# A change to a kernel

A Trainium2 kernel in raw Bass. Each change is traced through the code before it is run; then its result is given, and at the end why.

## The inputs

The reference program's inputs, by name, type and shape:

~~~text
L0_attn_x: float32 [16, 256, 128]
L0_attn_W_qkv: float32 [384, 128]
L0_attn_W_out: float32 [128, 128]
L0_ffn_centroids: float32 [16, 128]
L0_ffn_expert_biases: float32 [16]
L0_ffn_Wr: float32 [16, 128, 128]
L0_ffn_br: float32 [16, 128]
L0_ffn_Ws: float32 [2, 128, 128]
L0_ffn_bs: float32 [2, 128]
L1_attn_ln_gamma: float32 [128]
L1_attn_ln_beta: float32 [128]
L1_attn_w_qkv: float32 [128, 3072]
L1_attn_w_out: float32 [1024, 128]
L1_ffn_w1_w: float32 [512, 128]
L1_ffn_w1_s: float32 [512]
L1_ffn_w2_w: float32 [512, 128]
L1_ffn_w2_s: float32 [512]
L1_ffn_h1_w: float32 [512, 512]
L1_ffn_h1_s: float32 [512]
L1_ffn_h2_w: float32 [512, 512]
L1_ffn_h2_s: float32 [512]
L1_ffn_w3_w: float32 [128, 512]
L1_ffn_w3_s: float32 [128]
~~~

## The kernel

This version passes the check below. Parts that the changes do not touch are left out, as marked.

~~~python
import concourse.bass as bass
from concourse import mybir
from contextlib import ExitStack
def block_kernel(nc, x, w, const, out):
    F32 = mybir.dt.float32
    F32R = mybir.dt.float32r
    U32 = mybir.dt.uint32
    ALU = mybir.AluOpType
    ACT = mybir.ActivationFunctionType
    AX = mybir.AxisListType
    P = 128
    SEQS, LEN, E = x.shape
    T = LEN // P
    EPS = 1e-5
    LA_GROUPS, LA_PER_GROUP, LA_D = 4, 4, 8
# ... lines 16 to 18 left out
    HEADS, D = 16, 64
    PAIRS = HEADS // 2
    INNER = HEADS * D
    BLK = 512
    BLOCKS = 3 * INNER // BLK
    HALF = D // 2
    QUAD = P // HALF
    QUADS = HEADS // QUAD
    HID_T = 512 // P
    LAYERS = 4
    CHUNKS = 4
    CHUNK = SEQS * T // CHUNKS
    LA, MOE, SA, FFN = range(LAYERS)
    ctx = ExitStack()
    with ctx:
        def sb(name, shape, dt=F32):
            return ctx.enter_context(nc.sbuf_tensor(name, shape, dt))
        def sem(name):
            return ctx.enter_context(nc.semaphore(name))
# ... lines 38 to 45 left out
        yn = sb("yn", [P, T, E])
        xa = sb("xa", [P, T, E])
        xn = sb("xn", [P, T, E])
# ... lines 49 to 56 left out
        ysb = sb("ysb", [P, T, E])
        la_qkv = sb("la_qkv", [P, 3 * E])
        la_out = sb("la_out", [P, E])
# ... lines 60 to 62 left out
        br = sb("br", [P, E])
        WsT = sb("WsT", [P, 2, E])
        Wsh = sb("Wsh", [P, E])
# ... lines 66 to 69 left out
        w_out = sb("w_out", [P, PAIRS, E])
        wF = sb("wF", [P, (2 + 2 * HID_T) * HID_T * P])
        w1T, w2T = wF[:, 0:HID_T * P], wF[:, HID_T * P:2 * HID_T * P]
        h1T, h2T = (wF[:, (2 + k * HID_T) * HID_T * P:(2 + (k + 1) * HID_T) * HID_T * P]
                    .rearrange("p (k o) -> p k o", k=HID_T) for k in range(2))
        w3T = sb("w3T", [P, HID_T, E])
        fs = sb("fs", [P, 4, HID_T])
        s1h = sb("s1h", [P, HID_T])
        s12 = sb("s12", [P, HID_T])
        s3 = sb("s3", [P, E])
        first_set, second_set, third_set = ExitStack(), ExitStack(), ExitStack()
        def carver(work, size):
            top = [0]
            def carve(*shape):
                n = 1
                for s in shape:
                    n *= s
                a = work[:, top[0]:top[0] + n]
                top[0] += n
                assert top[0] <= size
                names = "abcde"[:len(shape)]
                if len(shape) > 1:
                    a = a.rearrange(f"p ({' '.join(names)}) -> p {' '.join(names)}",
                                    **{c: s for c, s in zip(names, shape)})
                return a
            return carve
        MOE_WORK, LA_WORK = 3400, 12288
        WrT = first_set.enter_context(nc.sbuf_tensor("WrT", [P, EXPERTS * E], F32))
        moe_work = first_set.enter_context(nc.sbuf_tensor("moe_work", [P, MOE_WORK], F32))
        sel = first_set.enter_context(nc.sbuf_tensor("sel", [P, EXPERTS, P], F32R))
        gT = first_set.enter_context(nc.sbuf_tensor("gT", [P, 2, LEN], F32R))
        br_hi = first_set.enter_context(nc.sbuf_tensor("br_hi", [P, E], F32R))
        br_lo = first_set.enter_context(nc.sbuf_tensor("br_lo", [P, E], F32R))
        la_work = first_set.enter_context(nc.sbuf_tensor("la_work", [P, LA_WORK], F32))
        CHECK = wF.shape[1] // SEQS
        cube = first_set.enter_context(nc.sbuf_tensor("cube", [P, 2, CHECK], F32))
        w_qkv = first_set.enter_context(nc.sbuf_tensor("w_qkv", [P, 3 * INNER], F32))
        first_set.close()
        SECOND = (2 * (2 * PAIRS * LEN + T * INNER) + 3 * QUAD * T * LEN + 2 * PAIRS * LEN + 4 * BLK
                  + 3 * HEADS * T)
        MOE_END = EXPERTS * E + MOE_WORK + EXPERTS * P + 2 * LEN + 2 * E
        assert SECOND >= MOE_END + LA_WORK + 2 * CHECK + 3 * INNER
        work2 = second_set.enter_context(nc.sbuf_tensor("work2", [P, SECOND], F32))
        w_hi = second_set.enter_context(nc.sbuf_tensor("w_hi", [P, 3 * INNER], F32R))
        w_lo = second_set.enter_context(nc.sbuf_tensor("w_lo", [P, 3 * INNER], F32R))
# ... lines 115 to 131 stand in the diff
            for k, (x_, y_) in enumerate(products):
                ins = nc.tensor.matmul(out, x_, y_, start=start and k == 0, stop=stop and k == len(products) - 1)
            return ins
        bank = [ctx.enter_context(nc.psum_tensor(f"bank{b}", [P, BLK], F32)) for b in range(8)]
        Y = bank[0]
        Yt = Y[:, 0:T * E].rearrange("p (t e) -> p t e", t=T)
        NT = Y[:, 256:256 + LEN]
        s_x = [sem(f"s_x{c}") for c in range(CHUNKS)]
        s_ident, s_const = sem("s_ident"), sem("s_const")
        s_w = [sem(f"s_w{l}") for l in range(LAYERS)]
# ... lines 142 to 147 left out
        y_ready = [sem(f"y_ready{l}") for l in range(LAYERS)]
# ... lines 149 to 154 left out
        n_xnT = [None, *(sem(f"n_xnT{r}") for r in range(1, 5))]
# ... lines 156 to 166 left out
        def i_is(i, *ns):
            return isinstance(i, int) and i in ns
        class Chain:
# ... lines 170 to 180 left out
            def end(self):
                assert self.k == self.n, (self.k, self.n)
# ... lines 183 to 200 left out
        def norm_vector(dve, r, ch, y_of, y_count=1, fine=False):
# ... lines 202 to 209 left out
            def post_stats(i, p):
                dve.wait_ge(y_ready[r - 1], (i + 1) * y_count)
# ... lines 212 to 248 left out
            pieces = [*with_aggregate(post_stats), post_apply]
# ... lines 250 to 267 left out
        def norm_tensor(pe, r, i, NT=NT):
            pe.wait_ge(n_xn[r], i + 1)
            pe.wait_ge(n_xnT[r], reached(i))
            for t in range(T):
                ins = nc.tensor.transpose(NT[:, t * P:(t + 1) * P], xn[:, t, :], ident[:, :])
            ins.then_inc(n_tp[r], 1)
        def norm_scalar(act, r, i, NT=NT):
            act.wait_ge(n_tp[r], i + 1)
            if r == 2:
                ins = nc.scalar.activation(seq_cols(XnT, i), NT, ACT.Identity, bias=gb[:, 1:2], scale=gb[:, 0:1])
            else:
                ins = nc.scalar.activation(seq_cols(XnT, i), NT, ACT.Copy)
            ins.then_inc(n_xnT[r], 1)
        def pool_xT(pool, l, i, p):
            last_use, per_seq = ((a_v, 1), (b_sh, 1))[l]
            pool.wait_ge(last_use, reached(per_seq * (i - 1)))
            if l == MOE and i_is(i, 0, 1):
                pool.wait_ge(a_v, SEQS)
                pool.wait_ge(n_xnT[1], i + 1)
            nc.gpsimd.tensor_copy(xT[:, p, :], seq_cols(XnT, i)).then_inc(x_ready[l], 1)
        carve = carver(la_work, LA_WORK)
# ... lines 289 to 295 left out
        at = at_all.rearrange("p (t g j l) -> p t g j l", t=T, g=LA_GROUPS, j=LA_PER_GROUP)
# ... lines 297 to 324 left out
        def la_v_tensor(pe, i, p):
# ... lines 326 to 328 left out
            pe.wait_ge(n_xnT[1], reached(i - 3))
# ... lines 330 to 379 left out
        def la_mask_pool(pool, i, t):
            wait_apart(pool, a_me, tiles_done(i, t), s_nhalf, 1)
            nc.gpsimd.tensor_tensor(at[:, t, 0, :, :], at[:, t, 0, :, :], tri4, ALU.mult).then_inc(a_ma, 1)
# ... lines 383 to 387 left out
        def la_ktok_scalar(act, i):
            act.wait_ge(a_kt, i + 1)
            act.wait_ge(a_sg, reached(i))
            nc.scalar.activation(ktok, KTB, ACT.Copy).then_inc(a_ktok, 1)
# ... lines 392 to 416 left out
        def la_sums_scalar(act, i, t):
            act.wait_ge(a_nd, tiles_done(i, t))
            act.wait_ge(a_tn, reached(T * i + t))
            nc.scalar.activation(nt, NB[:, :], ACT.Copy).then_inc(a_nt, 1)
# ... lines 421 to 442 left out
        def la_turn_scalar(act, i):
            act.wait_ge(a_ot, i + 1)
            act.wait_ge(y_ready[LA], reached(i))
            nc.scalar.activation(oT, TB[:, 0:LEN], ACT.Copy).then_inc(a_oT, 1)
        def la_out_tensor(pe, i):
# ... lines 448 to 451 left out
            ins.then_inc(y_ready[LA], 1)
# ... lines 453 to 502 left out
        carve = carver(moe_work, MOE_WORK)
# ... lines 504 to 528 left out
        y_ready[MOE] = b_main
# ... lines 530 to 593 left out
        def moe_gates_scalar(act, i, p):
# ... lines 595 to 597 left out
            nc.scalar.activation(gT[:, p, :], RB[:, 256:256 + LEN], ACT.Copy).then_inc(b_gs, 1)
# ... lines 599 to 620 left out
        def moe_far_scalar(act, i, k):
            act.wait_ge(b_gk, XPAIRS * i + k + 1)
            act.wait_ge(b_xgp, reached(far_done(i, k) - 1))
            nc.scalar.activation(gs, XB[k % 4][:, :], ACT.Copy).then_inc(b_ge, 1)
# ... lines 625 to 654 left out
        carve = carver(work2, SECOND)
# ... lines 656 to 667 left out
        SB_, PB, VB, OB = bank[1:5], bank[5:7], bank[7], bank[0]
        UB_ = {"q": PB[0], "k": PB[1], "v": VB}
        TURN_BANKS = (PB[0], VB, PB[0], PB[1])
        c_s, c_max, c_exp, c_rec, c_pn, c_pna, c_t, c_pta, c_ptv, c_v, c_oe, c_y = (
            sem(n) for n in ("c_s", "c_max", "c_exp", "c_rec", "c_pn", "c_pna", "c_t", "c_pta", "c_ptv", "c_v", "c_oe", "c_y"))
        c_whi, c_w, c_xhi, c_x = (sem(n) for n in ("c_whi", "c_w", "c_xhi", "c_x"))
        c_junit = sem("c_junit")
        c_jv = sem("c_jv")
        c_js = sem("c_js")
        c_rope = sem("c_rope")
        UNITS_S, ROPES, VS = 3 * QUADS, 2 * QUADS, QUADS
# ... lines 679 to 691 left out
        def sa_input_pool(pool, i, p):
            pool.wait_ge(n_xnT[2], i + 1)
            pool.wait_ge(c_junit, reached(UNITS_S * (i - 1)))
# ... lines 695 to 701 left out
        def sa_first_wait(pe, a, kind):
            k = 3 * a + KINDS.index(kind) - len(FIRST_BANKS)
            if k >= 0:
                a_, kind_ = k // 3, KINDS[k % 3]
                if kind_ == "v":
                    pe.wait_ge(c_js, a_ + 1)
                else:
                    pe.wait_ge(c_jv, ropes_done(0, a_, kind_))
        def sa_unit_tensor(pe, i, p, a, kind, bank_):
# ... lines 711 to 722 left out
            ins.then_inc(c_junit, 1)
        def sa_rope_vector(dve, i, a, kind, bank_, part):
            ru = 2 * a + "qk".index(kind)
            src = bank_[:, :].rearrange("p (s l) -> p s l", s=2)
            if part == 0:
                dve.wait_ge(c_junit, units_done(i, a, kind))
# ... lines 729 to 745 left out
        def sa_v_scalar(act, i, p, a, bank_):
            act.wait_ge(c_junit, units_done(i, a, "v"))
            t, b = a // 2, a % 2
            nc.scalar.activation(V[:, p, t, b * BLK:(b + 1) * BLK], bank_[:, :], ACT.Copy).then_inc(c_js, 1)
        def sa_scores_tensor(pe, i, p, a):
            n = i * QUADS + a
            pe.wait_ge(c_rope, ropes_done(i, a, "k"))
            pe.wait_ge(c_exp, QUAD * n)
            for t in range(T):
                for s in range(2):
                    for j in range(QUAD):
                        rows = slice(j * HALF, (j + 1) * HALF)
                        ins = nc.tensor.matmul(SB_[j][:, t * LEN:(t + 1) * LEN],
                                               QT[rows, p, a, s * LEN + t * P:s * LEN + (t + 1) * P],
                                               KT[rows, p, a, s * LEN:(s + 1) * LEN], start=(s == 0), stop=(s == 1))
                        if t == T - 1 and s == 1:
                            ins.then_inc(c_s, 1)
        def sa_max_vector(dve, i, a, j):
            n = i * QUADS + a
            dve.wait_ge(c_s, QUAD * n + j + 1)
            nc.vector.tensor_reduce(nmax[:, QUAD * a + j, :], SB_[j][:, :].rearrange("p (t k) -> p t k", t=T),
                                    AX.X, ALU.max, negate=True).then_inc(c_max, 1)
        def sa_exp_scalar(act, i, a, j):
            n, h = i * QUADS + a, QUAD * a + j
            act.wait_ge(c_max, QUAD * n + j + 1)
            act.wait_ge(c_t, reached(QUAD * (n - 2) + j + 1))
# ... lines 772 to 774 left out
            ins.then_inc(c_exp, 1)
        def sa_rec_vector(dve, i, a, k):
            n, h = i * QUADS + a, QUAD * a + 2 * k
            dve.wait_ge(c_exp, QUAD * n + 2 * k + 2)
# ... lines 779 to 784 left out
        def sa_norm_scalar(act, i, a, j):
            n, h = i * QUADS + a, QUAD * a + j
            act.wait_ge(c_rec, 2 * n + j // 2 + 1)
            for t in range(T):
                ins = nc.scalar.activation(pr[:, a % 2, j, t, :], pr[:, a % 2, j, t, :], ACT.Copy,
                                           scale=prec[:, h, t:t + 1])
            ins.then_inc(c_pna, 1)
        def sa_turn_tensor(pe, i, a, j):
            n = i * QUADS + a
            pe.wait_ge(c_pn if j == 0 else c_pna, n + 1 if j == 0 else (QUAD - 1) * n + j)
            more = not i_is(i, SEQS - 1)
            if j == 0:
                if more:
                    pe.wait_ge(c_jv, ropes_done(i + 1, a, "q"))
                else:
                    pe.wait_ge(c_ptv, 2 * (n - 1) + 1)
            elif j == 1:
                if more:
                    pe.wait_ge(c_js, VS * (i + 1) + a + 1)
                else:
                    pe.wait_ge(c_pta, 2 * (n - 1) + 2)
            elif j == 2:
                pe.wait_ge(c_pta, 2 * n + 1)
            else:
                if more:
                    pe.wait_ge(c_jv, ropes_done(i + 1, a, "k"))
                else:
                    pe.wait_ge(c_ptv, 2 * (n - 1) + 2)
            for kt in range(T):
                for t in range(T):
                    ins = nc.tensor.transpose(TURN_BANKS[j][:, kt * LEN + t * P:kt * LEN + (t + 1) * P],
                                              pr[:, a % 2, j, t, kt * P:(kt + 1) * P], ident[:, :])
            ins.then_inc(c_t, 1)
        def sa_turn_scalar(act, i, a, j):
            n = i * QUADS + a
            act.wait_ge(c_t, QUAD * n + j + 1)
            act.wait_ge(c_v, reached(2 * (n - 1) + 1))
            nc.scalar.activation(pT[:, j, :, :], TURN_BANKS[j][:, :].rearrange("p (t q) -> p t q", t=T), ACT.Copy)\
                .then_inc(c_pta, 1)
        def sa_turn_vector(dve, i, a, j):
            n = i * QUADS + a
            dve.wait_ge(c_t, QUAD * n + j + 1)
            dve.wait_ge(c_v, reached(2 * (n - 1) + 2))
            nc.vector.tensor_copy(pT[:, j, :, :], TURN_BANKS[j][:, :].rearrange("p (t q) -> p t q", t=T))\
                .then_inc(c_ptv, 1)
        def sa_pv_tensor(pe, i, p, a, k):
            n = i * QUADS + a
            pe.wait_ge(c_pta if k == 0 else c_ptv, 2 * n + 2)
            if k == 0:
                pe.wait_ge(c_oe, reached(n))
                if a == 0:
                    pe.wait_ge(c_js, VS * (i + 1))
            for kt in range(T):
                for e in range(2):
                    h = QUAD * a + 2 * k + e
                    ins = nc.tensor.matmul(OB[e * D:(e + 1) * D, k * LEN:(k + 1) * LEN], V[:, p, kt, h * D:(h + 1) * D],
                                           pT[:, 2 * k + e, kt, :], start=(kt == 0), stop=(kt == T - 1))
            ins.then_inc(c_v, 1)
        def sa_pv_scalar(act, i, p, a):
            act.wait_ge(c_v, 2 * (i * QUADS + a) + 2)
            nc.scalar.activation(oTs[:, p, 2 * a:2 * a + 2, :], OB[:, :].rearrange("p (q l) -> p q l", q=2), ACT.Copy)\
                .then_inc(c_oe, 1)
        def sa_out_tensor(pe, i, p, t, bank_):
            pe.wait_ge(c_oe, (i + 1) * QUADS)
            for q in range(PAIRS):
                ins = nc.tensor.matmul(bank_[:, 0:E], oTs[:, p, q, t * P:(t + 1) * P], w_out[:, q, :],
                                       start=(q == 0), stop=(q == PAIRS - 1))
            ins.then_inc(c_y, 1)
        def sa_out_scalar(act, i, t, bank_):
            act.wait_ge(c_y, T * i + t + 1)
            if t == 0:
                act.wait_ge(n_yn[3], reached(i))
            nc.scalar.activation(ysb[:, t, :], bank_[:, 0:E], ACT.Copy).then_inc(y_ready[SA], 1)
        SA_FIRST_PIECES = [(a, kind) for a in range(QUADS) for kind in "qk"][:ROUNDS[2] * 2]
        SA_FIRST_ROUNDS = SA_FIRST_PIECES[::2]
# ... lines 860 to 879 stand in the diff
            sem(n) for n in ("d_g", "d_u", "d_tanh", "d_gg", "d_h", "d_m1", "d_a1", "d_m2", "d_a2", "d_y"))
        d_whi, d_w, d_xhi, d_x, d_hhi, d_hs, d_fhi, d_fs = (
            sem(n) for n in ("d_whi", "d_w", "d_xhi", "d_x", "d_hhi", "d_hs", "d_fhi", "d_fs"))
# ... lines 883 to 891 stand in the diff
                dve.wait_ge(d_whi, k + 1)
                nc.vector.tensor_tensor(lo, full, hi, ALU.subtract).then_inc(d_w, 1)
        d_square, d_cube, d_excess, d_checked, d_row, d_count, d_ternary = (
            sem(n) for n in ("d_square", "d_cube", "d_excess", "d_checked", "d_row", "d_count", "d_ternary"))
        def ffn_excess_pool(pool, i, p):
            if i_is(i, 0):
                pool.wait_ge(s_w[FFN], 16 * 7)
# ... lines 899 to 906 left out
            row = excess[:, bass.ds(i, 1)] if not isinstance(i, int) else excess[:, i:i + 1]
            act.wait_ge(d_excess, i + 1)
            nc.scalar.activation(cube[:, p, :], cube[:, p, :], ACT.Abs, accum_out=row).then_inc(d_checked, 1)
        def ffn_row_vector(dve):
            dve.wait_ge(d_checked, SEQS)
# ... lines 912 to 919 stand in the diff
            dve.wait_ge(d_count, 1)
# ... lines 921 to 927 stand in the diff
            nc.vector.tensor_copy(xS[0][:, :], seq_cols(XnT, i)).then_inc(d_xhi, 1)
            dve.wait_ge(d_xhi, i + 1)
            nc.vector.tensor_tensor(xS[1][:, :], seq_cols(XnT, i), xS[0][:, :], ALU.subtract).then_inc(d_x, 1)
        def ffn_split_vector(dve, i, m, full, parts, hi_done, done):
# ... lines 932 to 936 left out
        def ffn_in_tensor(pe, i, short=False):
            pe.wait_ge(d_x, i + 1)
            for m in range(2):
                for banks, wS, done, empty in ((GB, w1S, d_g, d_gg), (UB, w2S, d_u, d_h)):
                    pe.wait_ge(empty, reached(2 * (i - 1) + m + 1))
                    for k in range(2):
                        o = slice((2 * m + k) * P, (2 * m + k + 1) * P)
                        ins = split_product(banks[m][:, k * LEN:(k + 1) * LEN], (wS[0][:, o], wS[1][:, o]),
                                            (xS[0][:, :], xS[1][:, :]), True, True, short)
                    ins.then_inc(done, 1)
        def ffn_in_scalar(act, i):
            for m in range(2):
                act.wait_ge(d_g, 2 * i + m + 1)
                act.wait_ge(d_gg, reached(2 * (i - 1) + m + 1))
                for k in range(2):
                    ob = 2 * m + k
                    ins = nc.scalar.activation(tg[:, m, k, :], GB[m][:, k * LEN:(k + 1) * LEN], ACT.Tanh,
                                               scale=s1h[:, ob:ob + 1])
                ins.then_inc(d_tanh, 1)
        def ffn_in_vector(dve, i):
            for m in range(2):
                dve.wait_ge(d_tanh, 2 * i + m + 1)
                dve.wait_ge(d_h, reached(2 * (i - 1) + m + 1))
                nc.vector.scalar_tensor_tensor(gg[:, m, :, :].rearrange("p k l -> p (k l)"),
                                               tg[:, m, :, :].rearrange("p k l -> p (k l)"), 1.0, GB[m][:, :],
# ... lines 962 to 965 left out
                for k in range(2):
                    ob = 2 * m + k
                    ins = nc.vector.scalar_tensor_tensor(hT[:, ob, :], UB[m][:, k * LEN:(k + 1) * LEN],
                                                         s12[:, ob:ob + 1], gg[:, m, k, :], ALU.mult, ALU.mult)
# ... lines 970 to 973 left out
                ffn_split_vector(dve, i, m, hT, hS, d_hhi, d_hs)
        def ffn_product(pe, src, wS, written, emptied, base, short):
            for m in range(2):
                pe.wait_ge(emptied, reached(base + m + 1))
                for k in range(2):
                    o = slice((2 * m + k) * P, (2 * m + k + 1) * P)
                    for kb in range(HID_T):
                        ins = split_product(HB[m][:, k * LEN:(k + 1) * LEN], (wS[0][:, kb, o], wS[1][:, kb, o]),
                                            (src[0][:, kb, :], src[1][:, kb, :]), kb == 0, kb == HID_T - 1,
                                            short)
                ins.then_inc(written, 1)
        def ffn_out_tensor(pe, i):
            pe.wait_ge(d_a2, 2 * (i + 1))
            pe.wait_ge(y_ready[FFN], reached(i))
            if i_is(i, 0):
                pe.wait_ge(n_xnT[3], SEQS)
            for t in range(T):
                for kb in range(HID_T):
                    ins = nc.tensor.matmul(Yt[:, t, :], f2[:, kb, t * P:(t + 1) * P], w3T[:, kb, :],
                                           start=(kb == 0), stop=(kb == HID_T - 1))
            ins.then_inc(d_y, 1)
        def ffn_out_vector(dve, i, p):
            dve.wait_ge(d_y, i + 1)
            nc.vector.tensor_tensor(yf[:, p, :, :], Yt,
                                    s3[:, :].rearrange("p (o e) -> p o e", o=1).to_broadcast([P, T, E]), ALU.mult)\
                .then_inc(y_ready[FFN], 1)
        block = ctx.enter_context(nc.Block())
        @block.sync
        def _(sp):
# ... lines 1003 to 1012 left out
            sp.dma_start(la_qkv[:, :], w["L0_attn_W_qkv"]).then_inc(s_w[LA], 16)
            sp.dma_start(la_out[:, :], w["L0_attn_W_out"]).then_inc(s_w[LA], 16)
# ... lines 1015 to 1018 left out
            for dst, src in ((centT[:, :], w["L0_ffn_centroids"]), (WrT[:, :], w["L0_ffn_Wr"]),
                             (WsT[:, :, :], w["L0_ffn_Ws"]),
                             (ebias[:, :], w["L0_ffn_expert_biases"].to_broadcast([P, EXPERTS]))):
                sp.dma_start(dst, src).then_inc(s_w[MOE], 16)
            for dst, src in ((gb[:, 0:1], w["L1_attn_ln_gamma"]), (gb[:, 1:2], w["L1_attn_ln_beta"]),
                             (w_qkv[:, :], w["L1_attn_w_qkv"]),
                             (w_out[:, :, :], w["L1_attn_w_out"].rearrange("(q p) e -> p q e", p=P))):
                sp.dma_start(dst, src).then_inc(s_w[SA], 16)
            for dst, src in ((w1T, w["L1_ffn_w1_w"]), (w2T, w["L1_ffn_w2_w"]),
# ... lines 1028 to 1032 left out
                sp.dma_start(dst, src).then_inc(s_w[FFN], 16)
# ... lines 1034 to 1038 left out
        def _(pool):
# ... lines 1040 to 1047 left out
            def la_step(i, p):
# ... lines 1049 to 1058 left out
                if i_is(i, 0, 1):
                    pool.wait_ge(s_w[SA], 16 * 4)
# ... lines 1061 to 1083 left out
            pool.wait_ge(n_xnT[1], SEQS)
# ... lines 1085 to 1102 left out
            for a, kind in FIRST_UNITS:
# ... lines 1104 to 1106 left out
                if (a, kind) in SA_FIRST_ROUNDS:
                    norm_pool(pool, 2, SEQS - 1, SA_FIRST_ROUNDS.index((a, kind)))
            def sa_step(i, p):
                more = not (i_is(i, SEQS - 1))
                for a in range(QUADS):
                    two = behind(i, 2)
                    if a == 0 and two is not None:
                        rstd_pool(pool, 3, two, 0)
                    if a == 1 and two is not None:
                        residual_pool(pool, 3, two)
                    if a == 2 and two is not None:
# ... lines 1118 to 1124 stand in the diff
                        sa_rope_pool(pool, i + 1, 1 - p, a, "k")
            over_sequences(pool, sa_step, 4)
            for i in (SEQS - 2, SEQS - 1):
                for k in range(ROUNDS[3]):
                    norm_pool(pool, 3, i, k)
# ... lines 1130 to 1135 left out
        def _(dve):
            chains = [Chain(dve, v_chain[r], n) for r, n in enumerate(
                (norm_marks(0), norm_marks(1), norm_marks(2), norm_marks(3), norm_marks(4)))]
            def run_piece(r, pieces, k, i, p):
                ch = chains[r]
                if k == 0:
                    ch.begin(i)
                ch.i = i
                pieces[k](i, p)
                if k == len(pieces) - 1:
                    ch.end()
# ... lines 1147 to 1159 left out
            def la_step(i, p):
                more, live = not i_is(i, SEQS - 1, SEQS), not i_is(i, SEQS)
# ... lines 1162 to 1164 left out
                if not i_is(i, 0, 1, 2):
                    run_piece(1, n1, 3, i - LA_TURN_LAG, 1 - p)
# ... lines 1167 to 1169 left out
                if not i_is(i, 0, 1):
                    run_piece(1, n1, 0, i - LA_LAG, p)
                if more:
# ... lines 1173 to 1175 left out
                if not i_is(i, 0, 1):
                    run_piece(1, n1, 1, i - LA_LAG, p)
                if more:
# ... lines 1179 to 1182 left out
                if not i_is(i, 0, 1):
                    run_piece(1, n1, 2, i - LA_LAG, p)
# ... lines 1185 to 1190 left out
            dve.wait_ge(s_w[MOE], 16 * 4)
# ... lines 1192 to 1196 left out
            run_piece(1, n1, 3, SEQS - 2, 0)
# ... lines 1198 to 1200 left out
            for k in range(len(n1)):
                run_piece(1, n1, k, SEQS - 1, 1)
# ... lines 1203 to 1209 left out
            def moe_step(i, p):
                for what, part in MOE_ORDER:
                    if what == "norm" and not i_is(i, 0):
                        run_piece(2, n2, part, i - 1, 1 - p)
# ... lines 1214 to 1221 left out
                    if what == "pair":
# ... lines 1223 to 1228 left out
            for a, kind in FIRST_UNITS:
                if kind == "v":
                    continue
                for part in range(2):
                    sa_rope_vector(dve, 0, a, kind, first_bank(a, kind), part)
                if (a, kind) in SA_FIRST_PIECES:
                    k = SA_FIRST_PIECES.index((a, kind))
# ... lines 1236 to 1241 stand in the diff
                    last = before(i, p, a)
                    more = not i_is(i, SEQS - 1)
                    for j in range(2):
                        sa_max_vector(dve, i, a, j)
                    if last:
                        for j in range(2, 4):
                            sa_turn_vector(dve, last[0], last[2], j)
                    for j in range(2, 4):
                        sa_max_vector(dve, i, a, j)
                    sa_rec_vector(dve, i, a, 0)
                    if more:
                        for part in range(2):
                            sa_rope_vector(dve, i + 1, a, "q", UB_["q"], part)
                    sa_rec_vector(dve, i, a, 1)
# ... lines 1256 to 1263 stand in the diff
                        run_piece(3, n3, k, of, p if back == 2 else 1 - p)
# ... lines 1265 to 1285 stand in the diff
                if more:
                    ffn_input_vector(dve, i + 1)
                for m in range(2):
                    dve.wait_ge(d_a1, 2 * i + m + 1)
# ... lines 1290 to 1295 stand in the diff
                    ffn_out_vector(dve, i - 1, 1 - p)
                    run_piece(4, n4, 0, i - 1, 1 - p)
                    run_piece(4, n4, 1, i - 1, 1 - p)
            over_sequences(dve, ffn_step)
            ffn_out_vector(dve, SEQS - 1, 1)
            for k in range(len(n4)):
                run_piece(4, n4, k, SEQS - 1, 1)
        @block.scalar
        def _(act):
# ... lines 1305 to 1310 left out
            def la_step(i, p):
                more, live = not i_is(i, SEQS - 1, SEQS), not i_is(i, SEQS)
# ... lines 1313 to 1316 left out
                if not i_is(i, 0, 1, 2):
                    norm_scalar(act, 1, i - LA_TURN_LAG, TB[:, 0:LEN])
                if more:
# ... lines 1320 to 1325 left out
                if more:
# ... lines 1327 to 1335 left out
            norm_scalar(act, 1, SEQS - 2, TB[:, 0:LEN])
            moe_gates_scalar(act, 0, 0)
            norm_scalar(act, 1, SEQS - 1, TB[:, 0:LEN])
            act.wait_ge(s_w[SA], 16 * 4)
# ... lines 1340 to 1343 left out
            def moe_step(i, p):
                more = not i_is(i, SEQS - 1, SEQS)
                if not i_is(i, 0, 1):
                    norm_scalar(act, 2, i - 2)
                if more:
# ... lines 1349 to 1353 left out
                if more:
# ... lines 1355 to 1357 left out
            for a in range(QUADS):
                sa_v_scalar(act, 0, 0, a, first_bank(a, "v"))
            norm_scalar(act, 2, SEQS - 1)
            def sa_step(i, p):
                for a in range(QUADS):
                    last = before(i, p, a)
                    for j in range(QUAD):
                        sa_exp_scalar(act, i, a, j)
                        if j == 1 and not i_is(i, SEQS - 1):
# ... lines 1367 to 1394 stand in the diff
                    for k in range(2):
                        ob = 2 * m + k
                        ins = nc.scalar.activation(dst[:, ob, :], HB[m][:, k * LEN:(k + 1) * LEN], ACT.Gelu,
                                                   scale=fs[:, 2 + product, ob:ob + 1])
                    ins.then_inc(done, 1)
# ... lines 1400 to 1405 stand in the diff
                    norm_scalar(act, 3, SEQS - 1)
                act.wait_ge(d_y, reached(i))
                gelu(i, 1, f2, d_m2, d_a2)
            over_sequences(act, ffn_step)
        @block.tensor
        def _(pe):
            pe.wait_ge(s_ident, 16)
            for c in range(CHUNKS):
                first_turn_tensor(pe, c)
            pe.wait_ge(z_xnT, CHUNKS)
            pe.wait_ge(s_w[LA], 32)
# ... lines 1417 to 1419 left out
            def la_step(i, p):
                more, live = not i_is(i, SEQS - 1, SEQS), not i_is(i, SEQS)
# ... lines 1422 to 1427 left out
                if not i_is(i, 0, 1, 2):
                    pe.wait_ge(a_state, i)
                    norm_tensor(pe, 1, i - LA_TURN_LAG, TB)
                if more:
# ... lines 1432 to 1436 left out
                if i_is(i, SEQS - 1, SEQS):
                    pe.wait_ge(n_xnT[1], i - LA_TURN_LAG + 1)
# ... lines 1439 to 1449 left out
            pe.wait_ge(s_w[MOE], 16 * 4)
# ... lines 1451 to 1454 left out
            norm_tensor(pe, 1, SEQS - 2, TB)
            moe_gates_tensor(pe, 0, 0)
            norm_tensor(pe, 1, SEQS - 1, TB)
            pe.wait_ge(n_xnT[1], SEQS)
# ... lines 1459 to 1468 left out
            def moe_step(i, p):
                more = not i_is(i, SEQS - 1)
                moe_shared_tensor(pe, i, p)
                for k in range(XPAIRS):
# ... lines 1473 to 1475 left out
                    elif more:
                        moe_spread_tensor(pe, i + 1, 1 - p, k - 4)
                    if k == 0 and not i_is(i, 0, 1):
                        norm_tensor(pe, 2, i - 2)
                    if k == 2 and more:
# ... lines 1481 to 1484 left out
            norm_tensor(pe, 2, SEQS - 2)
            pe.wait_ge(c_w, BLOCKS)
            for a, kind in FIRST_UNITS:
                sa_first_wait(pe, a, kind)
                for p in range(2):
                    if first_bank(a, kind) is YB_M[p]:
                        pe.wait_ge(n_yn[2], SEQS - 1 + p)
                sa_unit_tensor(pe, 0, 0, a, kind, first_bank(a, kind))
            norm_tensor(pe, 2, SEQS - 1)
# ... lines 1494 to 1552 stand in the diff
                        ffn_out_tensor(pe, i - 1)
                    if i_is(i, 0):
                        norm_tensor(pe, 3, SEQS - 1)
                        pe.wait_ge(d_w, EARLY + HID_T)
# ... lines 1557 to 1563 stand in the diff
            with pe.Else():
                ffn_steps(False)
            pe.end_ifs()
            ffn_out_tensor(pe, SEQS - 1)
_WEIGHTS = {
# ... lines 1569 to 1572 left out
    "L0_ffn_Wr": lambda a: a.transpose(2, 0, 1).reshape(a.shape[2], -1),
# ... lines 1574 to 1587 left out
def _quads(a):
    heads = a[:, :2048].reshape(128, 2, 4, 4, 2, 32).transpose(0, 1, 2, 4, 3, 5).reshape(128, 2048)
    laid = a.copy()
    laid[:, :2048] = heads
    return laid
# ... lines 1593 to 1610 left out
def kernel(**inputs):
# ... lines 1612 to 1617 left out
    def given(name, a):
        a = np.ascontiguousarray(a)
        arrays[f"in_{name}"] = a
        return nc.dram_tensor(f"in_{name}", a.shape, mb.dt.from_np(a.dtype), kind="ExternalInput").ap()
    x = given("x", np.asarray(inputs["L0_attn_x"]))
    w = {n: given(n, lay(np.asarray(inputs[n]))) for n, lay in _WEIGHTS.items()}
    scales = np.stack([np.asarray(inputs[f"L1_ffn_{n}_s"]).reshape(4, 128) for n in ("w1", "w2", "h1", "h2")])
    w["L1_ffn_scales"] = given("L1_ffn_scales", scales.transpose(2, 0, 1))
    const = {n: given(n, a) for n, a in _constants(np).items()}
    shape = inputs["L0_attn_x"].shape
    out = nc.dram_tensor("out_0", shape, mb.dt.float32, kind="ExternalOutput").ap()
# ... lines 1629 to 1631 left out
~~~

## The check

Each version is built for the chip and then run in the instruction-level simulator with its race detector on. The run must end, and the outputs must be finite and agree with the reference within bounds. A version can fail by a data race, a semaphore race, a deadlock, NaN or inf, wrong values, a read of memory that it has not written, or a refusal by the build. The simulator fills memory that was never written with NaN and refuses most reads of bytes that still belong to an earlier tile.

## Change 1, to the kernel above

~~~diff
--- before.py
+++ after.py
@@ -115,17 +115,37 @@
         sx_hi = second_set.enter_context(nc.sbuf_tensor("sx_hi", [P, 2, LEN], F32R))
         sx_lo = second_set.enter_context(nc.sbuf_tensor("sx_lo", [P, 2, LEN], F32R))
         second_set.close()
-        THIRD = 2 * 2 * 2 * LEN + 3 * HID_T * LEN + 2 * T * E
-        work3 = third_set.enter_context(nc.sbuf_tensor("work3", [P, THIRD], F32))
-        def pair(name, *shape):
-            return [third_set.enter_context(nc.sbuf_tensor(f"{name}_{part}", [P, *shape], F32R))
-                    for part in ("hi", "lo")]
-        h2S = pair("h2", HID_T, HID_T * P)
-        hS, f1S = pair("fh", HID_T, LEN), pair("ff", HID_T, LEN)
-        third_set.enter_context(nc.sbuf_tensor("gap", [P, SECOND - THIRD - 2 * (HID_T * HID_T * P + 2 * HID_T * LEN)],
-                                               F32))
-        w1S, w2S = pair("w1", HID_T * P), pair("w2", HID_T * P)
-        h1S, xS = pair("h1", HID_T, HID_T * P), pair("fx", LEN)
+        PR, OTS = 0, 3 * QUAD * T * LEN
+        V_ = OTS + 2 * PAIRS * LEN + 3 * HEADS * T
+        QT_ = V_ + 2 * T * INNER
+        KT_ = QT_ + 2 * QUADS * 2 * LEN
+        RC_ = KT_ + 2 * QUADS * 2 * LEN
+        laid = [0]
+        def third(name, at, *shape, dt=F32):
+            n = 1
+            for s in shape:
+                n *= s
+            if at > laid[0]:
+                third_set.enter_context(nc.sbuf_tensor(f"{name}_gap", [P, at - laid[0]], F32))
+            assert at >= laid[0]
+            laid[0] = at + n
+            return third_set.enter_context(nc.sbuf_tensor(name, [P, *shape], dt))
+        HALF_FF = HID_T * LEN
+        f1 = third("f1", PR, HID_T, LEN)
+        f2 = third("f2", PR + HALF_FF, HID_T, LEN)
+        f1S = [third(f"ff_{part}", PR + (2 + n) * HALF_FF, HID_T, LEN, dt=F32R) for n, part in enumerate(("hi", "lo"))]
+        yf = third("yf", PR + 4 * HALF_FF, 2, T, E)
+        tg = third("tg", OTS, 2, 2, LEN)
+        gg = third("gg", OTS + 4 * LEN, 2, 2, LEN)
+        hS = [third(f"fh_{part}", V_ + n * HALF_FF, HID_T, LEN, dt=F32R) for n, part in enumerate(("hi", "lo"))]
+        h2S = [third(f"h2_{part}", at, HID_T, HID_T * P, dt=F32R) for at, part in ((QT_, "hi"), (KT_, "lo"))]
+        hT = third("hT", RC_, HID_T, LEN)
+        w1S, w2S = ([third(f"{name}_{part}", SECOND + (2 * m + n) * HID_T * P, HID_T * P, dt=F32R)
+                     for n, part in enumerate(("hi", "lo"))] for m, name in enumerate(("w1", "w2")))
+        H1_ = SECOND + 4 * HID_T * P
+        h1S = [third(f"h1_{part}", H1_ + n * HID_T * HID_T * P, HID_T, HID_T * P, dt=F32R)
+               for n, part in enumerate(("hi", "lo"))]
+        xS = [third(f"fx_{part}", H1_ + 2 * HID_T * HID_T * P + n * LEN, LEN, dt=F32R) for n, part in enumerate(("hi", "lo"))]
         third_set.close()
         def split_product(out, a, b, start, stop, a_short=False):
             products = ((a[1], b[0]), (a[0], b[1]), (a[0], b[0]))[1 if a_short else 0:]
@@ -860,20 +880,14 @@
         SA_INPUT_SLOT = 1
         SA_PIECES = {3: (0, 1), 0: (1, 2), 1: (2, 2), 2: (3, 2)}
         SA_Y_SLOTS, SA_NT_SLOT = (1, 2), 3
-        YB = SB_[2]
+        def out_bank(i):
+            return PB[1] if i_is(i, SEQS - 1) else SB_[2]
         def before(i, p, a):
             if a > 0:
                 return i, p, a - 1
             return None if i_is(i, 0) else (i - 1, 1 - p, QUADS - 1)
         def behind(i, back):
             return None if isinstance(i, int) and i < back else i - back
-        carve = carver(work3, THIRD)
-        tg = carve(2, 2, LEN)
-        gg = carve(2, 2, LEN)
-        hT = carve(HID_T, LEN)
-        f1 = carve(HID_T, LEN)
-        f2 = carve(HID_T, LEN)
-        yf = carve(2, T, E)
         GB, UB = (bank[1], bank[3]), (bank[2], bank[4])
         HB = bank[5:7]
         d_g, d_u, d_tanh, d_gg, d_h, d_m1, d_a1, d_m2, d_a2, d_y = (
@@ -883,9 +897,9 @@
         ffn_weights = [(w1T, w1S[0][:, :], w1S[1][:, :]), (w2T, w2S[0][:, :], w2S[1][:, :])]
         for full, parts in ((h1T, h1S), (h2T, h2S)):
             ffn_weights += [(full[:, k, :], parts[0][:, k, :], parts[1][:, k, :]) for k in range(HID_T)]
-        def ffn_weights_scalar(act, pieces):
+        def ffn_weights_pool(pool, pieces):
             for k in pieces:
-                nc.scalar.activation(ffn_weights[k][1], ffn_weights[k][0], ACT.Copy).then_inc(d_whi, 1)
+                nc.gpsimd.tensor_copy(ffn_weights[k][1], ffn_weights[k][0]).then_inc(d_whi, 1)
         def ffn_weights_vector(dve, pieces):
             for k in pieces:
                 full, hi, lo = ffn_weights[k]
@@ -912,8 +926,6 @@
             nc.vector.tensor_reduce(ternary_row[:, :], excess[:, :], AX.X, ALU.add).then_inc(d_row, 1)
         def ffn_count_tensor(pe):
             pe.wait_ge(d_row, 1)
-            pe.wait_ge(c_js, SEQS * VS)
-            pe.wait_ge(c_pta, 2 * QUADS * SEQS)
             nc.tensor.matmul(VB[0:1, 0:1], ternary_row[:, :], tri[:, P - 1:P], start=True, stop=True)\
                 .then_inc(d_count, 1)
         def ffn_ternary_vector(dve):
@@ -921,7 +933,7 @@
             nc.vector.tensor_scalar(ternary[:, :], VB[0:1, 0:1], 0.0, None, ALU.is_equal)\
                 .then_inc(d_ternary, 1)
         EARLY = 2 + HID_T
-        EARLY_SLOTS = {0: (0, 1), 1: (2, 3), 2: (4, 5)}
+        WEIGHT_SLOTS = ((0, 1, 2), (3, 4, 5), (6, 7), (8, 9))
         def ffn_input_vector(dve, i):
             dve.wait_ge(n_xnT[3], i + 1)
             dve.wait_ge(d_u, reached(2 * i))
@@ -1118,7 +1130,15 @@
                         rstd_pool(pool, 3, two, 1)
                     if a == SA_INPUT_SLOT and not i_is(i, SEQS - 2, SEQS - 1):
                         sa_input_pool(pool, i + 2, p)
+                    if i_is(i, SEQS - 1):
+                        if a == 0:
+                            pool.wait_ge(s_w[FFN], 16 * 7)
+                            pool.wait_ge(c_junit, SEQS * UNITS_S)
+                            pool.wait_ge(c_exp, QUAD * QUADS * (SEQS - 1))
+                        ffn_weights_pool(pool, WEIGHT_SLOTS[a][:1])
                     sa_norm_pool(pool, i, a, 0)
+                    if i_is(i, SEQS - 1):
+                        ffn_weights_pool(pool, WEIGHT_SLOTS[a][1:])
                     if more:
                         sa_rope_pool(pool, i + 1, 1 - p, a, "q")
                     if more:
@@ -1236,6 +1256,7 @@
                     for piece in ((k // 2 * 3, k // 2 * 3 + 1) if k % 2 == 0 else (k // 2 * 3 + 2,)):
                         run_piece(2, n2, piece, SEQS - 1, 1)
             ffn_row_vector(dve)
+            ffn_ternary_vector(dve)
             n3 = norm_vector(dve, 3, chains[3], lambda p: ysb, T)
             def sa_step(i, p):
                 for a in range(QUADS):
@@ -1256,8 +1277,10 @@
                     if more:
                         for part in range(2):
                             sa_rope_vector(dve, i + 1, a, "k", UB_["k"], part)
-                    elif a in EARLY_SLOTS:
-                        ffn_weights_vector(dve, EARLY_SLOTS[a])
+                    else:
+                        if a == QUADS - 1:
+                            ffn_input_vector(dve, 0)
+                        ffn_weights_vector(dve, WEIGHT_SLOTS[a])
                     k, back = SA_PIECES[a]
                     of = behind(i, back)
                     if of is not None:
@@ -1265,21 +1288,16 @@
             over_sequences(dve, sa_step, 4)
             for j in range(2, 4):
                 sa_turn_vector(dve, SEQS - 1, QUADS - 1, j)
-            for k in range(1, len(n3)):
-                run_piece(3, n3, k, SEQS - 2, 0)
             nc.vector.tensor_scalar(s1h[:, :], fs[:, 0, :], 0.5, None, ALU.mult).then_inc(s_fs, 1)
             dve.wait_ge(s_fs, 1)
             nc.vector.tensor_tensor(s12[:, :], s1h[:, :], fs[:, 1, :], ALU.mult).then_inc(s_fs, 1)
             dve.wait_ge(s_fs, 2)
-            ffn_input_vector(dve, 0)
-            ffn_ternary_vector(dve)
-            run_piece(3, n3, 0, SEQS - 1, 1)
+            run_piece(3, n3, 1, SEQS - 2, 0)
             ffn_in_vector(dve, 0)
-            run_piece(3, n3, 1, SEQS - 1, 1)
-            ffn_weights_vector(dve, range(EARLY, EARLY + HID_T // 2))
-            run_piece(3, n3, 2, SEQS - 1, 1)
-            ffn_weights_vector(dve, range(EARLY + HID_T // 2, EARLY + HID_T))
-            run_piece(3, n3, 3, SEQS - 1, 1)
+            for k in range(2, len(n3)):
+                run_piece(3, n3, k, SEQS - 2, 0)
+            for k in range(2):
+                run_piece(3, n3, k, SEQS - 1, 1)
             n4 = norm_vector(dve, 4, chains[4], lambda p: yf[:, p, :, :])
             def ffn_step(i, p):
                 more, behind = not i_is(i, SEQS - 1), not i_is(i, 0)
@@ -1290,6 +1308,9 @@
                     if m == 0:
                         dve.wait_ge(d_m2, reached(2 * i))
                     ffn_split_vector(dve, i, m, f1, f1S, d_fhi, d_fs)
+                if i_is(i, 0):
+                    for k in range(2, len(n3)):
+                        run_piece(3, n3, k, SEQS - 1, 1)
                 if more:
                     ffn_in_vector(dve, i + 1)
                 if behind:
@@ -1367,28 +1388,22 @@
                             sa_v_scalar(act, i + 1, 1 - p, a, UB_["v"])
                     sa_norm_scalar(act, i, a, 1)
                     if a == SA_NT_SLOT and behind(i, 2) is not None:
-                        norm_scalar(act, 3, i - 2, YB[:, 0:LEN])
+                        norm_scalar(act, 3, i - 2, out_bank(i)[:, 0:LEN])
                     for j in range(2, 4):
                         sa_norm_scalar(act, i, a, j)
                     if a in SA_Y_SLOTS and not i_is(i, 0):
-                        sa_out_scalar(act, i - 1, SA_Y_SLOTS.index(a), YB)
+                        sa_out_scalar(act, i - 1, SA_Y_SLOTS.index(a), out_bank(i))
                     for j in range(2):
                         sa_turn_scalar(act, i, a, j)
                     if last:
                         sa_pv_scalar(act, *last)
-                    if i_is(i, SEQS - 1) and a in EARLY_SLOTS:
-                        if a == 0:
-                            act.wait_ge(s_w[FFN], 16 * 7)
-                            act.wait_ge(c_junit, SEQS * UNITS_S)
-                        ffn_weights_scalar(act, EARLY_SLOTS[a])
             over_sequences(act, sa_step, 4)
-            sa_pv_scalar(act, SEQS - 1, 1, QUADS - 1)
-            for t in range(T):
-                sa_out_scalar(act, SEQS - 1, t, SB_[2 + t])
-            norm_scalar(act, 3, SEQS - 2, SB_[0][:, 0:LEN])
             act.wait_ge(s_fs, 2)
             ffn_in_scalar(act, 0)
-            ffn_weights_scalar(act, range(EARLY, EARLY + HID_T))
+            sa_pv_scalar(act, SEQS - 1, 1, QUADS - 1)
+            act.wait_ge(c_y, T * SEQS)
+            for t in range(T):
+                sa_out_scalar(act, SEQS - 1, t, VB[:, t * E:(t + 1) * E])
             def gelu(i, product, dst, written, done):
                 for m in range(2):
                     act.wait_ge(written, 2 * i + m + 1)
@@ -1400,6 +1415,8 @@
             def ffn_step(i, p):
                 act.wait_ge(d_fs, reached(2 * i))
                 gelu(i, 0, f1, d_m1, d_a1)
+                if i_is(i, 0):
+                    norm_scalar(act, 3, SEQS - 2)
                 if not (i_is(i, SEQS - 1)):
                     ffn_in_scalar(act, i + 1)
                 if i_is(i, 0):
@@ -1494,59 +1511,75 @@
             pe.wait_ge(c_jv, ROPES)
             pe.wait_ge(c_js, VS)
             pe.wait_ge(n_xnT[2], SEQS)
+            ffn_count_tensor(pe)
             def sa_step(i, p):
                 for a in range(QUADS):
                     n = i * QUADS + a
                     last = before(i, p, a)
                     more = not i_is(i, SEQS - 1)
-                    sa_scores_tensor(pe, i, p, a)
+                    if more or a == 0:
+                        sa_scores_tensor(pe, i, p, a)
                     if last:
-                        for j in range(2, 4):
-                            sa_turn_tensor(pe, last[0], last[2], j)
+                        sa_turn_tensor(pe, last[0], last[2], 2)
+                        if not more and a - 1 in SA_Y_SLOTS:
+                            pe.wait_ge(y_ready[SA], T * (i - 1) + SA_Y_SLOTS.index(a - 1) + 1)
+                        sa_turn_tensor(pe, last[0], last[2], 3)
+                    if i_is(i, 0) and a == 0:
+                        pe.wait_ge(d_ternary, 1)
                     if more:
                         pe.wait_ge(c_pta, reached(2 * n))
                         sa_unit_tensor(pe, i + 1, 1 - p, a, "v", UB_["v"])
+                    if last:
+                        sa_pv_tensor(pe, *last, 0)
                     if more:
                         pe.wait_ge(c_ptv, reached(2 * (n - 1) + 1))
                         sa_unit_tensor(pe, i + 1, 1 - p, a, "q", UB_["q"])
                         pe.wait_ge(c_ptv, reached(2 * (n - 1) + 2))
                         sa_unit_tensor(pe, i + 1, 1 - p, a, "k", UB_["k"])
                     if last:
-                        for k in range(2):
-                            sa_pv_tensor(pe, *last, k)
+                        sa_pv_tensor(pe, *last, 1)
                     if a in SA_Y_SLOTS and not i_is(i, 0):
-                        pe.wait_ge(c_exp, QUAD * n + 3)
-                        sa_out_tensor(pe, i - 1, 1 - p, SA_Y_SLOTS.index(a), YB)
+                        if more:
+                            pe.wait_ge(c_exp, QUAD * n + 3)
+                        else:
+                            pe.wait_ge(c_ptv, 2 * n)
+                        sa_out_tensor(pe, i - 1, 1 - p, SA_Y_SLOTS.index(a), out_bank(i))
                     if a == SA_NT_SLOT and behind(i, 2) is not None:
-                        pe.wait_ge(c_exp, QUAD * n + 3)
-                        norm_tensor(pe, 3, i - 2, YB)
+                        if more:
+                            pe.wait_ge(c_exp, QUAD * n + 3)
+                        else:
+                            pe.wait_ge(c_ptv, 2 * n)
+                        norm_tensor(pe, 3, i - 2, out_bank(i))
+                    if not more:
+                        if a < QUADS - 1:
+                            sa_scores_tensor(pe, i, p, a + 1)
+                        else:
+                            pe.wait_ge(d_w, 2)
+                            pe.wait_ge(c_exp, QUAD * QUADS * SEQS)
+                            ffn_in_tensor(pe, 0)
                     for j in range(2):
                         sa_turn_tensor(pe, i, a, j)
-                    if a in SA_Y_SLOTS and not i_is(i, 0):
+                    if more and a in SA_Y_SLOTS and not i_is(i, 0):
                         pe.wait_ge(y_ready[SA], T * (i - 1) + SA_Y_SLOTS.index(a) + 1)
-                    if a == SA_NT_SLOT and behind(i, 2) is not None:
+                    if more and a == SA_NT_SLOT and behind(i, 2) is not None:
                         pe.wait_ge(n_xnT[3], i - 1)
             over_sequences(pe, sa_step, 4)
-            for j in range(2, 4):
-                sa_turn_tensor(pe, SEQS - 1, QUADS - 1, j)
+            sa_turn_tensor(pe, SEQS - 1, QUADS - 1, 2)
+            pe.wait_ge(n_xnT[3], SEQS - 2)
+            sa_turn_tensor(pe, SEQS - 1, QUADS - 1, 3)
             for k in range(2):
                 sa_pv_tensor(pe, SEQS - 1, 1, QUADS - 1, k)
-            pe.wait_ge(c_exp, QUAD * QUADS * SEQS)
+            pe.wait_ge(c_pta, 2 * QUADS * SEQS)
             for t in range(T):
-                sa_out_tensor(pe, SEQS - 1, 1, t, SB_[2 + t])
-            norm_tensor(pe, 3, SEQS - 2, SB_[0])
-            ffn_count_tensor(pe)
+                sa_out_tensor(pe, SEQS - 1, 1, t, VB[:, t * E:(t + 1) * E])
             pe.wait_ge(d_w, EARLY)
-            pe.wait_ge(n_xnT[3], SEQS - 1)
-            pe.wait_ge(y_ready[SA], T * SEQS)
-            pe.wait_ge(c_pta, 2 * QUADS * SEQS)
             pe.wait_ge(c_ptv, 2 * QUADS * SEQS)
-            pe.wait_ge(c_oe, QUADS * SEQS)
-            ffn_in_tensor(pe, 0)
             def ffn_steps(short):
                 def ffn_step(i, p):
                     pe.wait_ge(d_hs, 2 * (i + 1))
                     ffn_product(pe, hS, h1S, d_m1, d_a2, 2 * (i - 1), short)
+                    if i_is(i, 0):
+                        norm_tensor(pe, 3, SEQS - 2)
                     if not i_is(i, SEQS - 1):
                         ffn_in_tensor(pe, i + 1, short)
                     if not i_is(i, 0):
@@ -1557,7 +1590,6 @@
                     pe.wait_ge(d_fs, 2 * (i + 1))
                     ffn_product(pe, f1S, h2S, d_m2, d_a1, 2 * i, short)
                 over_sequences(pe, ffn_step)
-            pe.wait_ge(d_ternary, 1)
             is_ternary = pe.value_load(ternary[0:1, 0:1], min_val=0, max_val=1)
             with pe.If(is_ternary):
                 ffn_steps(True)
~~~

### Trace

1. Hunks in order.
 - The third set is re-laid by `third(name, at, ...)` at named offsets over the attention buffers.
 - `YB` becomes `out_bank(i)`: `PB[1]` in the last sequence, else `SB_[2]`. The `work3` carve goes.
 - High weight halves move from ACT to Pool (`ffn_weights_pool`, `d_whi`).
 - `ffn_count_tensor` loses its `c_js` and `c_pta` waits. `WEIGHT_SLOTS` replaces `EARLY_SLOTS`.
 - Pool gains weights in the last `sa_step`, with three waits.
 - DVE: the ternary test goes early, input 0 and all weights go into the last step, and norm pieces are reordered.
 - ACT: `ffn_in_scalar(0)` precedes the last pv copy, outputs come from `VB`, and norm SEQS-2 goes into FFN step 0.
 - PE: count early, pv split, scores pre-issued in the last step, `ffn_in_tensor(0)` in its slot 3, tail rewritten.

2. Offsets, with LEN=256, T=2, E=128, QUAD=QUADS=4, INNER=1024. OTS=6144, V_=6144+4096+96=10336, QT_=14432, KT_=18528, RC_=22624, SECOND=24672. Placements: f1 0, f2 1024, ff 2048 and 3072, yf 4096 to 4608, tg 6144, gg 7168, fh 10336 and 11360, h2 14432 and 18528, hT 22624 to 23648, w1 24672, w2 25696, h1 26720 and 28768, fx 30816 and 31072. They ascend, so `assert at >= laid[0]` holds. w and h1 fill the 6144 words of w_hi and w_lo, and fx fills `sx_hi`. Total extent is no larger than the second set's. The carve of `work2` is in left-out lines, so the match to pr, pT, oTs, V, QT, KT rests on the names.

3. Do the Pool weight copies overwrite live attention data? w1, w2 and h1 lie on the projection weights, which only `sa_unit_tensor` still reads. `pool.wait_ge(c_junit, SEQS * UNITS_S)` covers every unit. `h2S` covers QT and KT for p=0, which is sequence SEQS-2. `pool.wait_ge(c_exp, QUAD * QUADS * (SEQS - 1))` means all its exponentials are done, so its scores were read. Sequence SEQS-1 uses p=1, the next 2048 words. The DVE low halves follow through `d_whi`. Closed by those two waits.

4. Does `d_whi` stay consistent? Pool alone now raises it, for pieces 0..9 in order: `(0,1,2),(3,4,5),(6,7),(8,9)`. DVE waits `k + 1` in the same order. The source wF is covered by `s_w[FFN]` at 16*7 on Pool. SBUF to SBUF `tensor_copy` is legal on GpSimd, and the Trainium skill's PSUM page forbids that engine only PSUM.

5. Could Pool and DVE block each other in the last step? Slot 0: Pool copies piece 0, then `sa_norm_pool` needs DVE's rec, which DVE issues before its weights; pieces 1 and 2 follow and release DVE. DVE's norm pieces come after, and Pool's slot 1 residual needs the piece from DVE's slot 0. There is no cycle in the printed order.

6. Early count: it writes `VB[0:1, 0:1]`. Is bank 7 free? PE has just waited `c_jv` ROPES, `c_js` VS and `n_xnT[2]` SEQS, so all first units are evacuated. DVE runs the ternary test straight after `ffn_row_vector`, and PE waits `d_ternary` 1 in step 0, slot 0, before the v unit writes VB. The later `value_load` no longer has a wait beside it, but the same engine passed this one. No gap there.

7. Split pv in a middle slot, n. pv part 0 of n-1 waits `c_pta` 2(n-1)+2 = 2n, which the v unit just waited for, and `c_oe` n-1, raised at the end of ACT's previous slot. Part 1 waits `c_ptv` 2n. ACT reads OB only after `c_v` has both. Bank 0 is never read and written together.

8. Last step, slots 0 to 3. Slot 0 runs scores(0), old turns 2 and 3, pv, then scores(1) after `c_exp` 4(n+1)-equivalent, so SB banks are drained of max and exp. Slot 1: `c_ptv` 2n drains PB[1], then output t=0 goes there. ACT's copy in slot 1 needs only `c_y`. In slot 2, PE waits `y_ready[SA]` T(SEQS-2)+1 before turn 3 reuses PB[1]. Slot 3 waits for +2, then `norm_tensor(3, SEQS-3, PB[1])` after `c_ptv`. After the loop `n_xnT[3]` SEQS-2 precedes the last turn 3. DVE can meet each `c_ptv` since its leading max reads scores issued one slot earlier. Every PB[1] handover has a wait.

9. `ffn_in_tensor(0)` in slot 3 writes banks 1 to 4. Are they idle? `c_exp` 16*SEQS says so, and each exp follows its max. Operands: `d_w` 2 gives w1 and w2; `d_x` 1 comes from DVE's slot 3, where `ffn_input_vector(0)` precedes the weights and waits `n_xnT[3]` 1, long met. fx replaces `sx_hi`, whose last reader precedes DVE's final rope wait on `c_junit`. PE, waiting on `d_x`, has already issued all that DVE needs before it.

10. FFN temporaries against attention still running. tg and gg lie on oTs p=0, last read by output of SEQS-2 in slots 1 and 2; ACT writes tg after `d_g`, issued later on PE, whose matmuls the TensorE page says complete in program order. Sequence SEQS-1 writes oTs p=1, at OTS+2048. fh lies on V p=0, whose last pv is slot 0; V p=1 starts at V_+2048, where fh ends. hT sits on rope scratch, finished before the last scores. f1, f2, ff and yf on pr and pT come only after `d_m1`, behind all turns and pv.

11. PE tail: `c_pta` 2*QUADS*SEQS frees VB, then two output groups share bank 7 on separate columns. The second `start` clears bits of a finished group, which the PSUM page says leaves its data. ACT waits `c_y` T*SEQS before reading, so no collision with the second group. `sa_out_scalar` needs `n_yn[3]` SEQS-1, given by DVE piece 1 of SEQS-2, which runs before `ffn_in_vector(0)`.

12. FFN step 0 cycle question. PE: product, norm SEQS-2 into bank 0 (`c_oe` was fully waited), `ffn_in_tensor(1)`, norm SEQS-1, `d_w` 10, second product. DVE: pieces 2,3 of SEQS-2 and 0,1 of SEQS-1 first, then input 1, f1 split, pieces 2,3 of SEQS-1, `ffn_in_vector(1)`. ACT: gelu, norm SEQS-2, `ffn_in_scalar(1)`, norm SEQS-1. The f1 split needs only gelu, which needs the first product. Piece 3 of SEQS-1 needs at most the transpose of SEQS-2, already ahead on PE. `run_piece` sequences stay whole per norm. HB is free through `c_ptv` all and `n_xnT[3]` SEQS-2.

13. Weighing: no fault follows from the printed lines. The riskiest new access is writing `h2S` over QT and KT while sequence SEQS-1 still computes, closed by Pool's `c_exp` wait and the p=0 half. Residual doubt lies in the unseen carve order and norm waits. The forecast is a pass.

Verdict before the run: it passes the check (chance of passing: 77 in 100).

### Result

The version passed the check. It also gave the right result on a Trainium2 chip.

## Why change 1 passed

A near version deadlocked:

~~~text
DeadlockException: Deadlock detected!
simulate(): machine quiescent with 10 timeline(s) still parked — deadlock:
  Core 0: DVE waits for PE, PE waits for DVE.
  The program has branches, so an instruction said to be still to come may never run.
  Core 0: DVE is stuck at I-4112 (TensorScalarPtr, kernel.py:262): n_tp3 (Sem152) is 14 and must be >= 15. PE I-11115 (Matmult, kernel.py:292) would add 1, but comes 19 instructions after I-11092, where PE is stuck; 3 more instructions would add to it.
[cut]
~~~

From that version to this one:

~~~diff
--- before.py
+++ after.py
@@ -1297,5 +1297,5 @@
             for k in range(2, len(n3)):
                 run_piece(3, n3, k, SEQS - 2, 0)
-            for k in range(len(n3)):
+            for k in range(2):
                 run_piece(3, n3, k, SEQS - 1, 1)
             n4 = norm_vector(dve, 4, chains[4], lambda p: yf[:, p, :, :])
@@ -1309,4 +1309,7 @@
                         dve.wait_ge(d_m2, reached(2 * i))
                     ffn_split_vector(dve, i, m, f1, f1S, d_fhi, d_fs)
+                if i_is(i, 0):
+                    for k in range(2, len(n3)):
+                        run_piece(3, n3, k, SEQS - 1, 1)
                 if more:
                     ffn_in_vector(dve, i + 1)
@@ -1413,8 +1416,9 @@
                 act.wait_ge(d_fs, reached(2 * i))
                 gelu(i, 0, f1, d_m1, d_a1)
+                if i_is(i, 0):
+                    norm_scalar(act, 3, SEQS - 2)
                 if not (i_is(i, SEQS - 1)):
                     ffn_in_scalar(act, i + 1)
                 if i_is(i, 0):
-                    norm_scalar(act, 3, SEQS - 2)
                     norm_scalar(act, 3, SEQS - 1)
                 act.wait_ge(d_y, reached(i))
@@ -1575,4 +1579,6 @@
                     pe.wait_ge(d_hs, 2 * (i + 1))
                     ffn_product(pe, hS, h1S, d_m1, d_a2, 2 * (i - 1), short)
+                    if i_is(i, 0):
+                        norm_tensor(pe, 3, SEQS - 2)
                     if not i_is(i, SEQS - 1):
                         ffn_in_tensor(pe, i + 1, short)
@@ -1580,5 +1586,4 @@
                         ffn_out_tensor(pe, i - 1)
                     if i_is(i, 0):
-                        norm_tensor(pe, 3, SEQS - 2)
                         norm_tensor(pe, 3, SEQS - 1)
                         pe.wait_ge(d_w, EARLY + HID_T)
~~~

The place most at risk is FFN step 0, where DVE and PE each wait for the other's later work. In the near version DVE ran every piece of norm SEQS-1 before `ffn_step`. The message has it stuck on `n_tp3` at 14, needing 15. By `norm_tensor`'s one increment per sequence, the missing one is the transpose of SEQS-2. PE would issue it 19 instructions further on, after `ffn_in_tensor(pe, i + 1, short)`. The message does not name PE's wait; likely it is `pe.wait_ge(d_x, i + 1)`, value 2, which `ffn_input_vector(dve, i + 1)` raises inside the step that DVE has not reached.

In this version `norm_tensor(pe, 3, SEQS - 2)` stands directly after the first `ffn_product`, ahead of `ffn_in_tensor`. DVE runs only `range(2)` of SEQS-1 before the loop, and pieces 2 and 3 after `ffn_input_vector` and the f1 split. That split needs only the gelu of the first product, so PE reaches the transpose first. By the printed order either move alone would break this cycle (not run).

The rule comes from the code and the message: each engine runs its queue in order, so a wait may not stand ahead of work that its own producer needs. The chip's right result is separate evidence.

The trace in hindsight. Step 12 decided it: "needs at most the transpose of SEQS-2, already ahead on PE" names the very increment that the near version lacked. Step 8 has one false sentence: ACT's copy in slot 1 does not need only `c_y`, because `sa_out_scalar` with `t == 0` also waits for `n_yn[3]` to reach SEQS-2; the pass shows that this wait is met. The numbers recount: SECOND is 24672, RC_ 22624, `d_w` 10 is EARLY 6 plus HID_T 4, and bank 0's `c_oe` is fully waited through `sa_out_tensor`. Steps 2, 5, 10, 11 and 12 rest partly on left-out lines: the carve of work2, the Pool residual, the rope scratch, and the waits inside the norm pieces. The pass settles the doubt over carve order and norm waits for the check, and the correct chip output supports it there.

To carry over. When norm pieces on one engine and the transposes that they wait for on another are moved around a pipelined step, list both queues in order and check that no wait stands ahead of an instruction its producer is itself waiting for.
